# A change to a kernel

A Trainium2 kernel in Tile for eight cores. Each change is traced through the code before it is run; then its result is given, and at the end why.

## The inputs

From the reference program:

~~~python
kernel_name = 'mk_adaln_ffn_d1_seqx_r4_022e07'
_drawn_inputs = setup_float32
def setup_float32(seed: int=0):
    np.random.seed(seed)
    _w = jnp.asarray
    def _rec_inputs():
        import jax
        import jax.numpy as jnp
        _rk = jax.random.key(0)
        x = -8.015e-05 + 0.9999 * jax.random.normal(jax.random.fold_in(_rk, 1), (16, 256, 512), jnp.float32)
        _lenS = 256 - jax.random.randint(jax.random.fold_in(_rk, 7), (16,), 0, max(1, 256 // 4) + 1, jnp.int32)
        _lenS2 = 256 - jax.random.randint(jax.random.fold_in(_rk, 8), (16,), 0, max(1, 256 // 4) + 1, jnp.int32)
        cond_1024 = 0.00191187 + 0.999416 * jax.random.normal(jax.random.fold_in(_rk, 11), (16, 256), jnp.float32)
        return (x, cond_1024)
    x, cond_1024 = _rec_inputs()
    def _L0_cond_setup():
        import jax, jax.numpy as jnp
        import numpy as np
        B, N, V_DIM, Q_DIM = (64, 100, 512, 256)
        key = jax.random.key(0)
        k1, k2, k3, k4 = jax.random.split(key, 4)
        v = jax.random.normal(k1, (B, N, V_DIM), dtype=jnp.float32)
        q = jax.random.normal(k2, (B, Q_DIM), dtype=jnp.float32)
        W3 = jax.random.normal(k3, (Q_DIM, V_DIM), dtype=jnp.float32) * (1.0 / np.sqrt(Q_DIM))
        b3 = jnp.zeros((V_DIM,), dtype=jnp.float32)
        W2 = jax.random.normal(k4, (V_DIM, V_DIM), dtype=jnp.float32) * (1.0 / np.sqrt(V_DIM))
        b2 = jnp.zeros((V_DIM,), dtype=jnp.float32)
        return {'v': v, 'q': q, 'W3': W3, 'b3': b3, 'W2': W2, 'b2': b2}
    _L0_cond_all = _L0_cond_setup()
    _L0_cond_in = {k: v for k, v in _L0_cond_all.items() if k in ('W3', 'b3', 'W2', 'b2')}
    del _L0_cond_all
    def _L0_ffn_setup():
        import jax, jax.numpy as jnp
        import numpy as np
        def ternary_quantize(t, threshold, scale):
            return jnp.where(t > threshold, scale, jnp.where(t < -threshold, -scale, 0.0)).astype(t.dtype)
        key = jax.random.key(0)
        k1, k2, k3 = jax.random.split(key, 3)
        B, S, D = (4, 1024, 512)
        x = jax.random.normal(k1, (B, S, D), dtype=jnp.float32)
        weight = jax.random.normal(k2, (D, D), dtype=jnp.float32) * 0.02
        rram_variation = jax.random.normal(k3, (D, D), dtype=jnp.float32) * 0.05
        return {'x': x, 'weight': weight, 'rram_variation': rram_variation}
    _L0_ffn_all = _L0_ffn_setup()
    _L0_ffn_in = {k: v for k, v in _L0_ffn_all.items() if k in ('weight', 'rram_variation')}
    del _L0_ffn_all
    return {'x': x, 'cond_1024': cond_1024, 'L0_cond_W3': _L0_cond_in['W3'], 'L0_cond_b3': _L0_cond_in['b3'], 'L0_cond_W2': _L0_cond_in['W2'], 'L0_cond_b2': _L0_cond_in['b2'], 'L0_ffn_weight': _L0_ffn_in['weight'], 'L0_ffn_rram_variation': _L0_ffn_in['rram_variation']}
def setup_float32(seed=0):
    import zlib
    import numpy as np
    out = dict(_drawn_inputs(seed))
    spreads = {'L0_cond_b3': (0.0, 0.1), 'L0_cond_b2': (0.0, 2.0)}
    factors = {}
    for name, (base, spread) in spreads.items():
        noise = np.random.default_rng([zlib.crc32(name.encode()), seed]).standard_normal(out[name].shape)
        drawn = base * np.exp(spread * noise) if base else spread * noise
        out[name] = jnp.asarray(drawn.astype(out[name].dtype))
    for name, factor in factors.items():
        out[name] = (out[name] * factor).astype(out[name].dtype)
    return out
def setup_inputs():
    return {k: jnp.asarray(v).astype(jnp.bfloat16) for k, v in setup_float32(0).items()}
~~~

## The kernel

This version passes the check below.

~~~python
from concourse import bass, mybir
from concourse.libnrt import (
    PhysicalAddress,
    get_dma_mask_from_physical,
    logical_to_physical_core_id,
)
from concourse.masks import make_identity
BF = mybir.dt.bfloat16
F32 = mybir.dt.float32
F16 = mybir.dt.float16
ALU = mybir.AluOpType
ACT = mybir.ActivationFunctionType
ENG = mybir.EngineType
ARMS = 128
TH_W, SC_W = 0.2, 0.6
N_WARM = 5
K_ORDER = ((1, 2, 3, 0), (0, 1, 2, 3))
T0, T1, T2, T3 = (0, 0), (0, 1), (1, 0), (1, 1)
WRITES = (
    (T0, (0, 1, 1)), (T0, (1, 2, 1)), (T0, (2, 3, 1)), (T0, (4, 5, 1)), (T0, (5, 7, 1)), (T1, (0, 1, 1)),
    (T0, (3, 8, 4)), (T1, (1, 2, 1)), (T1, (2, 5, 2)), (T1, (5, 7, 1)), (T2, (0, 1, 1)), (T1, (3, 8, 4)),
    (T2, (1, 2, 1)), (T2, (2, 5, 2)), (T2, (5, 7, 1)), (T3, (0, 2, 1)), (T2, (3, 8, 4)), (T3, (4, 6, 1)),
    (T3, (2, 7, 4)), (T3, (3, 8, 4)),
)
HALVED = (1, 2, 4)
REMOTE = [w for w in WRITES if w[1] != (0, 1, 1)]
def input_shard_spec():
    chip = ("core_a", "core_b", "hbm")
    quad = ("core_b", "hbm")
    return {
        "x": (chip, None, None),
        "cond_1024": ("core_a", None),
        "L0_cond_W3": (None, quad),
        "L0_cond_b3": (quad,),
        "L0_ffn_weight": (quad, None),
        "L0_ffn_rram_variation": (quad, None),
    }
def _peers(arm):
    r = arm.logical % 8
    first = arm.logical - r
    phys = [
        logical_to_physical_core_id(first + k, arm.node_id_4, trn_type="TRN2")
        for k in range(8)
    ]
    return r, phys
def _send(cc, arm, copies):
    transfers = []
    share = 16 // len(copies)
    for n, (src, dsts) in enumerate(copies):
        mask = ((1 << share) - 1) << (share * n)
        targets = []
        for phys, ap, sem in dsts:
            mask &= get_dma_mask_from_physical(arm.pa.phys, phys)
            pa = PhysicalAddress.from_phys(phys)
            targets.append(bass.Dst(ap, rid=pa.rid, pnc=pa.pnc, write_sem=sem.sem))
        transfers.append(
            bass.RemoteDMATransfer(
                dma_engine_mask=mask, srcs=[bass.Src(src)], dsts=targets, alu_op=bass.HOSTGEN_ALU_COPY
            )
        )
    cc.remote_dma_fused(transfers)
def _sem_index(rank, tile):
    return next(n for n, (t, rs) in enumerate(REMOTE) if t == tile and rank in range(*rs))
def kernel(tc, ins, outs):
    with tc.manual_schedule(engines={ENG.PE, ENG.DVE, ENG.Activation, ENG.SP, ENG.Pool}):
        _kernel(tc, ins, outs[0])
def _kernel(tc, ins, out):
    nc = tc.nc
    out_v = out[:, :, :].rearrange("(r b) (p j) f -> b p r j f", r=8, j=2)
    with (
        tc.sbuf_pool(name="sb", bufs=1) as sb,
        tc.psum_pool(name="psx", bufs=2) as psx,
        tc.psum_pool(name="psh", bufs=4) as psh,
        tc.psum_pool(name="psy", bufs=2) as psy,
    ):
        wT = [sb.tile([128, 4, 2, 128], BF, name=f"wT{h}") for h in range(2)]
        recv = [sb.tile([128, 8, 2, 512], BF, name=f"recv{b}") for b in range(2)]
        qe = sb.tile([128, 4, 2], F32, name="qe")
        ld = _loads(nc, sb, ins)
        with tc.collective(
            replica_groups=[list(range(8))],
            shared_outs=[t[:] for t in wT + recv + [qe]],
            sems=5 + len(REMOTE),
        ) as cc:
            _body(tc, nc, cc, sb, psx, psh, psy, wT, recv, qe, ld, out_v)
def _loads(nc, sb, ins):
    x, cond = ins["x"], ins["cond_1024"]
    W3, b3 = ins["L0_cond_W3"], ins["L0_cond_b3"]
    W2, b2 = ins["L0_cond_W2"], ins["L0_cond_b2"]
    w_sb = sb.tile([128, 512], BF, name="w_sb")
    r_sb = sb.tile([128, 512], BF, name="r_sb")
    cond_sb = sb.tile([8, 256], BF, name="cond_sb")
    b3_sb = sb.tile([1, 128], BF, name="b3_sb")
    b2_sb = sb.tile([4, 128], BF, name="b2_sb")
    W3_sb = sb.tile([128, 2, 128], BF, name="W3_sb")
    x_sb = [[sb.tile([128, 512], BF, name=f"x_sb{b}_{j}") for j in range(2)] for b in range(2)]
    W2_sb = [sb.tile([128, 512], BF, name=f"W2_sb{k}") for k in range(4)]
    x_v = [x[b].rearrange("(p j) f -> j p f", j=2) for b in range(2)]
    nc.sync.dma_start(out=w_sb[:], in_=ins["L0_ffn_weight"][:, :])
    nc.scalar.dma_start(out=r_sb[:], in_=ins["L0_ffn_rram_variation"][:, :])
    nc.sync.dma_start(out=W3_sb[:], in_=W3[:, :].rearrange("(p k) d -> p k d", k=2))
    for j in range(2):
        nc.sync.dma_start(out=x_sb[0][j][:], in_=x_v[0][j])
    for k in K_ORDER[0][:3]:
        nc.sync.dma_start(out=W2_sb[k][:], in_=W2[k * 128 : (k + 1) * 128, :])
    nc.sync.dma_start(out=b2_sb[:], in_=b2[:].rearrange("(c p) -> c p", p=128))
    zero = sb.tile([128, 512], BF, name="zero")
    nc.vector.memset(zero[:], 0.0)
    nc.gpsimd.dma_start(out=cond_sb[:], in_=cond[:, :])
    nc.gpsimd.dma_start(out=b3_sb[:], in_=b3[:].unsqueeze(0))
    ident = sb.tile([128, 128], BF, name="ident")
    make_identity(nc, ident[:])
    return w_sb, r_sb, cond_sb, b3_sb, b2_sb, W3_sb, x_sb, W2_sb, ident, zero, x_v[1], W2
def _body(tc, nc, cc, sb, psx, psh, psy, wT, recv, qe, ld, out_v):
    w_sb, r_sb, cond_sb, b3_sb, b2_sb, W3_sb, x_sb, W2_sb, ident, zero, x_v1, W2 = ld
    qsem, wsem, csem, osem = cc.sems[0], cc.sems[1:3], cc.sems[3:5], cc.sems[5:]
    osb = [recv[b][:, 0, :, :] for b in range(2)]
    avg = sb.tile([128, 1], BF, name="avg")
    nc.vector.memset(avg[:], 1.0 / 256.0)
    id_w = sb.tile([128, 128], F16, name="id_w")
    id_r = sb.tile([128, 128], BF, name="id_r")
    nc.vector.tensor_scalar(id_w[:], ident[:], 0.5 * SC_W, None, ALU.mult)
    nc.vector.tensor_scalar(id_r[:], ident[:], 0.5, None, ALU.mult)
    warm = sb.tile([128, 1], F32, name="warm")
    nc.scalar.activation(warm[:], avg[:], ACT.Identity)
    pz = psh.tile([128, 512], F32, name="pz", tag="ph")
    def keep_warm(cols):
        nc.tensor.matmul(pz[:, :cols], lhsT=zero[:, :128], rhs=zero[:, :cols], start=True, stop=True)
    for _ in range(N_WARM):
        keep_warm(512)
    for _ in range(2):
        keep_warm(128)
    mine = [sb.tile([128, 2, 128], BF, name=f"mine{h}") for h in range(2)]
    tern = [sb.tile([128, 256], F16, name=f"tern{h}") for h in range(2)]
    pw = [psh.tile([128, 2, 128], F32, name=f"pw{h}", tag="ph") for h in range(2)]
    pos = [sb.tile([128, 256], F16, name=f"pos{h}") for h in range(2)]
    neg = [sb.tile([128, 256], F16, name=f"neg{h}") for h in range(2)]
    half = [w_sb[:, h * 256 : (h + 1) * 256] for h in range(2)]
    nc.vector.tensor_scalar(pos[0][:], half[0], TH_W, None, ALU.is_gt)
    nc.vector.tensor_scalar(neg[0][:], half[0], -TH_W, None, ALU.is_lt)
    nc.vector.tensor_scalar(pos[1][:], half[1], TH_W, None, ALU.is_gt)
    nc.vector.tensor_tensor(tern[0][:], pos[0][:], neg[0][:], ALU.subtract)
    nc.vector.tensor_scalar(neg[1][:], half[1], -TH_W, None, ALU.is_lt)
    def prep_ternary(h):
        for i in range(2):
            nc.tensor.matmul(
                pw[h][:, i, :], lhsT=tern[h][:, i * 128 : (i + 1) * 128], rhs=id_w[:], start=(i == 0), stop=False,
                skip_group_check=True,
            )
    def prep_rram(h):
        for i in range(2):
            nc.tensor.matmul(
                pw[h][:, i, :], lhsT=r_sb[:, (2 * h + i) * 128 : (2 * h + i + 1) * 128], rhs=id_r[:],
                start=False, stop=True, skip_group_check=True,
            )
        nc.scalar.copy(mine[h][:], pw[h][:])
    pc = psy.tile([128, 16], BF, name="pc", tag="y")
    cond_v = cond_sb[:].rearrange("b (p k) -> b k p", k=2)
    for k in range(2):
        nc.tensor.transpose(pc[:, 8 * k : 8 * k + 8], cond_v[:, k, :], ident[:8, :8])
    condT = sb.tile([128, 2, 8], BF, name="condT")
    nc.vector.tensor_copy(condT[:], pc[:].rearrange("p (k b) -> p k b", k=2))
    k = K_ORDER[0][3]
    nc.vector.memset(W2_sb[k][:, 0:1], 0.0)
    nc.sync.dma_start(out=W2_sb[k][:], in_=W2[k * 128 : (k + 1) * 128, :])
    pb3 = psy.tile([128, 1], BF, name="pb3", tag="y")
    nc.tensor.transpose(pb3[:], b3_sb[:], ident[:1, :1])
    b3T = sb.tile([128, 1], F32, name="b3T")
    nc.vector.tensor_copy(b3T[:], pb3[:])
    nc.vector.tensor_tensor(tern[1][:], pos[1][:], neg[1][:], ALU.subtract)
    prep_ternary(0)
    pq = psy.tile([128, 8], F32, name="pq", tag="y")
    for k in range(2):
        nc.tensor.matmul(pq[:], lhsT=W3_sb[:, k, :], rhs=condT[:, k, :], start=(k == 0), stop=(k == 1))
    qmine = sb.tile([128, 8], F32, name="qmine")
    prep_rram(0)
    nc.vector.tensor_scalar(qmine[:], pq[:], b3T[:], 0.0, ALU.add, ALU.max)
    nc.vector.memset(x_sb[1][0][:, 0:1], 0.0)
    nc.sync.dma_start(out=x_sb[1][0][:], in_=x_v1[0])
    def transpose_x(b, dst, j, cs):
        for c in cs:
            nc.tensor.transpose(dst[:, c, :], x_sb[b][j][:, c * 128 : (c + 1) * 128], ident[:])
    def sum_x(b):
        pm = psy.tile([128, 4], F32, name=f"pm{b}", tag="y")
        for c in range(4):
            for j in range(2):
                nc.tensor.matmul(
                    pm[:, c : c + 1], lhsT=x_sb[b][j][:, c * 128 : (c + 1) * 128],
                    rhs=avg[:], start=(j == 0), stop=(j == 1),
                )
        mean = sb.tile([128, 4], F32, name=f"mean{b}")
        nc.vector.tensor_copy(mean[:], pm[:])
        return mean
    def px_tiles():
        return [psx.tile([128, 4, 128], BF, name=f"px{j}", tag="px") for j in range(2)]
    px = [px_tiles()]
    transpose_x(0, px[0][0], 0, (1, 2, 3))
    mean = [sum_x(0)]
    prep_ternary(1)
    prep_rram(1)
    for arm in tc.SwitchCoreId([ENG.Pool], n=ARMS):
        r, phys = _peers(arm)
        q = r % 4
        quad = phys[r - q : r - q + 4]
        _send(cc, arm, [(qmine[:, 2 * i : 2 * i + 2], [(quad[i], qe[:, q, :], qsem)]) for i in range(4)])
        for h in range(2):
            dst = wT[h][:, q, :, :]
            near = [(quad[q], dst, wsem[h]), (quad[q ^ 1], dst, wsem[h])]
            far = [(quad[q ^ 2], dst, csem[h])]
            for dsts in ((near, far), (far, near))[h]:
                _send(cc, arm, [(mine[h][:], dsts)])
        for h in range(2):
            got = wT[h][:, q ^ 2, :, :]
            cc.wait_inc(csem[h], 16, acquire=[got])
            _send(cc, arm, [(got, [(quad[q ^ 1], got, wsem[h])])])
    cc.wait_inc(qsem, 16, acquire=[qe[:]])
    for h in range(2):
        cc.wait_inc(wsem[h], 48, acquire=[wT[h][:]])
    xsT = [
        [[sb.tile([128, 128], F16, name=f"xsT{b}_{c}_{j}") for j in range(2)] for c in range(4)]
        for b in range(2)
    ]
    hq = [[sb.tile([128, 2, 128], BF, name=f"hq{t}_{g}") for g in range(2)] for t in range(4)]
    th = sb.tile([128, 4], F32, name="th")
    def scale_x(b):
        px_0 = psh.tile([128, 1, 128], BF, name="px_0", tag="ph") if b == 0 else px[b][0]
        transpose_x(b, px_0, 0, (0,))
        transpose_x(b, px[b][1], 1, range(4))
        mq = sb.tile([128, 4], F32, name=f"mq{b}")
        nc.vector.tensor_tensor(mq[:], mean[b][:], qe[:, :, b], ALU.mult)
        for c in K_ORDER[0]:
            nc.vector.tensor_scalar(
                xsT[b][c][0][:], (px[b][0] if c else px_0)[:, c, :], mean[b][:, c : c + 1], qe[:, c, b : b + 1], ALU.add, ALU.mult
            )
        for c in K_ORDER[1]:
            nc.scalar.activation(
                xsT[b][c][1][:], px[b][1][:, c, :], ACT.Identity, bias=mq[:, c : c + 1], scale=qe[:, c, b : b + 1]
            )
            if (b, c) == (0, 0):
                nc.scalar.copy(x_sb[1][1][:, 0:1], zero[:, 0:1])
                nc.sync.dma_start(out=x_sb[1][1][:], in_=x_v1[1])
    ph = {}
    def gemm1(t, ks, by_k):
        b, j = divmod(t, 2)
        order = K_ORDER[t % 2]
        if 0 in ks:
            ph[t] = [psh.tile([128, 2, 128], F32, name="ph") for _ in range(2)]
        ks = [order[n] for n in ks]
        def mm(o, k):
            nc.tensor.matmul(
                ph[t][o // 2][:, o % 2, :], lhsT=W2_sb[k][:, o * 128 : (o + 1) * 128], rhs=xsT[b][k][j][:],
                start=(k == order[0] and (o % 2 == 0 or not by_k)), stop=(k == order[-1]),
                skip_group_check=True,
            )
        for k, o in [(k, o) for k in ks for o in range(4)] if by_k else [(k, o) for o in range(4) for k in ks]:
            mm(o, k)
    def quantize(t):
        for g in range(2):
            nc.vector.tensor_tensor(
                hq[t][g][:], ph[t][g][:],
                th[:, 2 * g : 2 * g + 2].unsqueeze(2).to_broadcast([128, 2, 128]), ALU.is_gt,
            )
    py = {}
    def gemm2_begin(t, on_act):
        b, j = divmod(t, 2)
        pool, tag = (psx, "px") if t == 3 else (psy, "y")
        py[t] = [pool.tile([128, 256], F32, name="py", tag=tag) for g in range(2)]
        for g in on_act:
            nc.tensor.matmul(
                py[t][g][:], lhsT=ident[:], rhs=x_sb[b][j][:, g * 256 : (g + 1) * 256], start=True, stop=False
            )
    def gemm2(t, on_act, order):
        b, j = divmod(t, 2)
        for g, k in order:
            nc.tensor.matmul(
                py[t][g][:].rearrange("p (a b) -> p a b", a=2), lhsT=hq[t][k // 2][:, k % 2, :],
                rhs=wT[k // 2][:, 2 * g : 2 * g + 2, k % 2, :],
                start=(k == 0 and g not in on_act), stop=(k == 3),
            )
            if k < 3:
                continue
            cols = slice(g * 256, (g + 1) * 256)
            if g in on_act:
                nc.scalar.copy(osb[b][:, j, cols], py[t][g][:])
            else:
                nc.vector.tensor_tensor(osb[b][:, j, cols], py[t][g][:], x_sb[b][j][:, cols], ALU.add)
    by_half = [[(g, k) for g in range(2) for k in (2 * h, 2 * h + 1)] for h in range(2)]
    by_col = [(g, k) for g in range(2) for k in range(4)]
    scale_x(0)
    gemm1(0, (0, 1), True)
    pb = psy.tile([128, 4], BF, name="pb", tag="y")
    nc.tensor.transpose(pb[:], b2_sb[:], ident[:4, :4])
    nc.vector.tensor_scalar(th[:], pb[:], -1.0 / 256.0, 0.33 / 256.0, ALU.mult, ALU.add)
    gemm1(0, (2, 3), True)
    quantize(0)
    gemm2_begin(0, (0,))
    gemm1(1, range(2), True)
    gemm2(0, (0,), by_half[0])
    gemm2(0, (0,), by_half[1])
    gemm1(1, range(2, 4), True)
    quantize(1)
    px.append(px_tiles())
    transpose_x(1, px[1][0], 0, (1, 2, 3))
    mean.append(sum_x(1))
    scale_x(1)
    for t in (1, None, 2, 3):
        if t is None:
            for u in (2, 3):
                gemm1(u, range(4), False)
                quantize(u)
            continue
        gemm2_begin(t, (1,))
        gemm2(t, (1,), by_col)
    for arm in tc.SwitchCoreId([ENG.Pool, ENG.SP], n=ARMS):
        r, phys = _peers(arm)
        if r:
            for t in range(4):
                b, j = divmod(t, 2)
                sem = osem[_sem_index(r, (b, j))]
                for cols in (slice(0, 256), slice(256, 512)) if t == 0 and r in HALVED else (slice(0, 512),):
                    _send(cc, arm, [(osb[b][:, j, cols], [(phys[0], recv[b][:, r, j, cols], sem)])])
            continue
        for (b, j), ranks in WRITES:
            senders = [s for s in range(*ranks) if s]
            if senders:
                inc = sum(get_dma_mask_from_physical(phys[s], phys[0]).bit_count() for s in senders)
                halves = 2 if (b, j) == T0 and ranks[0] in HALVED else 1
                got = recv[b][:, slice(senders[0], *ranks[1:]), j, :]
                cc.wait_inc(osem[REMOTE.index(((b, j), ranks))], inc * halves, acquire=[got])
            nc.sync.dma_start(out=out_v[b, :, slice(*ranks), j, :], in_=recv[b][:, slice(*ranks), j, :])
~~~

## The check

Each version is built for the chip and then run in the instruction-level simulator with its race detector on. The run must end, and the outputs must be finite and agree with the reference within bounds. A version can fail by a data race, a semaphore race, a deadlock, NaN or inf, wrong values, a read of memory that it has not written, or a refusal by the build. The simulator fills memory that was never written with NaN and refuses most reads of bytes that still belong to an earlier tile. Tile gives a tile its slot at its first write; tiles of one tag take their slots in the order in which the code first writes them, while other ready work may be reordered; a deadlock over slots is found when the kernel is built.

## Change 1, to the kernel above

~~~diff
--- before.py
+++ after.py
@@ -103,11 +103,11 @@
         nc.sync.dma_start(out=x_sb[0][j][:], in_=x_v[0][j])
     for k in K_ORDER[0][:3]:
         nc.sync.dma_start(out=W2_sb[k][:], in_=W2[k * 128 : (k + 1) * 128, :])
-    nc.sync.dma_start(out=b2_sb[:], in_=b2[:].rearrange("(c p) -> c p", p=128))
     zero = sb.tile([128, 512], BF, name="zero")
     nc.vector.memset(zero[:], 0.0)
     nc.gpsimd.dma_start(out=cond_sb[:], in_=cond[:, :])
     nc.gpsimd.dma_start(out=b3_sb[:], in_=b3[:].unsqueeze(0))
+    nc.gpsimd.dma_start(out=b2_sb[:], in_=b2[:].rearrange("(c p) -> c p", p=128))
     ident = sb.tile([128, 128], BF, name="ident")
     make_identity(nc, ident[:])
     return w_sb, r_sb, cond_sb, b3_sb, b2_sb, W3_sb, x_sb, W2_sb, ident, zero, x_v[1], W2
@@ -144,16 +144,16 @@
     def prep_ternary(h):
         for i in range(2):
             nc.tensor.matmul(
-                pw[h][:, i, :], lhsT=tern[h][:, i * 128 : (i + 1) * 128], rhs=id_w[:], start=(i == 0), stop=False,
+                pw[h][:, i, :], lhsT=tern[h][:, i * 128 : (i + 1) * 128], rhs=id_w[:], start=False, stop=True,
                 skip_group_check=True,
             )
+        nc.scalar.copy(mine[h][:], pw[h][:])
     def prep_rram(h):
         for i in range(2):
             nc.tensor.matmul(
                 pw[h][:, i, :], lhsT=r_sb[:, (2 * h + i) * 128 : (2 * h + i + 1) * 128], rhs=id_r[:],
-                start=False, stop=True, skip_group_check=True,
-            )
-        nc.scalar.copy(mine[h][:], pw[h][:])
+                start=(i == 0), stop=False, skip_group_check=True,
+            )
     pc = psy.tile([128, 16], BF, name="pc", tag="y")
     cond_v = cond_sb[:].rearrange("b (p k) -> b k p", k=2)
     for k in range(2):
@@ -168,15 +168,15 @@
     b3T = sb.tile([128, 1], F32, name="b3T")
     nc.vector.tensor_copy(b3T[:], pb3[:])
     nc.vector.tensor_tensor(tern[1][:], pos[1][:], neg[1][:], ALU.subtract)
+    prep_rram(0)
     prep_ternary(0)
     pq = psy.tile([128, 8], F32, name="pq", tag="y")
     for k in range(2):
         nc.tensor.matmul(pq[:], lhsT=W3_sb[:, k, :], rhs=condT[:, k, :], start=(k == 0), stop=(k == 1))
     qmine = sb.tile([128, 8], F32, name="qmine")
-    prep_rram(0)
     nc.vector.tensor_scalar(qmine[:], pq[:], b3T[:], 0.0, ALU.add, ALU.max)
-    nc.vector.memset(x_sb[1][0][:, 0:1], 0.0)
-    nc.sync.dma_start(out=x_sb[1][0][:], in_=x_v1[0])
+    prep_rram(1)
+    prep_ternary(1)
     def transpose_x(b, dst, j, cs):
         for c in cs:
             nc.tensor.transpose(dst[:, c, :], x_sb[b][j][:, c * 128 : (c + 1) * 128], ident[:])
@@ -194,10 +194,16 @@
     def px_tiles():
         return [psx.tile([128, 4, 128], BF, name=f"px{j}", tag="px") for j in range(2)]
     px = [px_tiles()]
-    transpose_x(0, px[0][0], 0, (1, 2, 3))
+    transpose_x(0, px[0][0], 0, (1,))
     mean = [sum_x(0)]
-    prep_ternary(1)
-    prep_rram(1)
+    pb = psy.tile([128, 4], BF, name="pb", tag="y")
+    nc.tensor.transpose(pb[:], b2_sb[:], ident[:4, :4])
+    th = sb.tile([128, 4], F32, name="th")
+    nc.vector.tensor_scalar(th[:], pb[:], -1.0 / 256.0, 0.33 / 256.0, ALU.mult, ALU.add)
+    transpose_x(0, px[0][0], 0, (2, 3))
+    px_0 = psh.tile([128, 1, 128], BF, name="px_0", tag="ph")
+    transpose_x(0, px_0, 0, (0,))
+    transpose_x(0, px[0][1], 1, (0, 1))
     for arm in tc.SwitchCoreId([ENG.Pool], n=ARMS):
         r, phys = _peers(arm)
         q = r % 4
@@ -221,29 +227,32 @@
         for b in range(2)
     ]
     hq = [[sb.tile([128, 2, 128], BF, name=f"hq{t}_{g}") for g in range(2)] for t in range(4)]
-    th = sb.tile([128, 4], F32, name="th")
     def scale_x(b):
-        px_0 = psh.tile([128, 1, 128], BF, name="px_0", tag="ph") if b == 0 else px[b][0]
-        transpose_x(b, px_0, 0, (0,))
-        transpose_x(b, px[b][1], 1, range(4))
         mq = sb.tile([128, 4], F32, name=f"mq{b}")
-        nc.vector.tensor_tensor(mq[:], mean[b][:], qe[:, :, b], ALU.mult)
-        for c in K_ORDER[0]:
+        on_dve = [(c, 0) for c in K_ORDER[0]]
+        on_act = [(c, 1) for c in K_ORDER[1]]
+        if b == 0:
+            on_act.insert(0, on_dve.pop())
+        for n, (c, j) in enumerate(on_dve):
             nc.vector.tensor_scalar(
-                xsT[b][c][0][:], (px[b][0] if c else px_0)[:, c, :], mean[b][:, c : c + 1], qe[:, c, b : b + 1], ALU.add, ALU.mult
-            )
-        for c in K_ORDER[1]:
+                xsT[b][c][j][:], px[b][j][:, c, :], mean[b][:, c : c + 1], qe[:, c, b : b + 1], ALU.add, ALU.mult
+            )
+            if n == 0:
+                nc.vector.tensor_tensor(mq[:], mean[b][:], qe[:, :, b], ALU.mult)
+            if (b, n) == (0, 1):
+                nc.vector.memset(x_sb[1][0][:, 0:1], 0.0)
+                for i in range(2):
+                    nc.sync.dma_start(out=x_sb[1][i][:], in_=x_v1[i])
+        for c, j in on_act:
+            src = px[b][j][:, c, :] if (b, j) != (0, 0) else px_0[:, c, :]
             nc.scalar.activation(
-                xsT[b][c][1][:], px[b][1][:, c, :], ACT.Identity, bias=mq[:, c : c + 1], scale=qe[:, c, b : b + 1]
-            )
-            if (b, c) == (0, 0):
-                nc.scalar.copy(x_sb[1][1][:, 0:1], zero[:, 0:1])
-                nc.sync.dma_start(out=x_sb[1][1][:], in_=x_v1[1])
+                xsT[b][c][j][:], src, ACT.Identity, bias=mq[:, c : c + 1], scale=qe[:, c, b : b + 1]
+            )
     ph = {}
-    def gemm1(t, ks, by_k):
+    def gemm1(t, ks, by_k, os=range(4)):
         b, j = divmod(t, 2)
         order = K_ORDER[t % 2]
-        if 0 in ks:
+        if 0 in ks and 0 in os:
             ph[t] = [psh.tile([128, 2, 128], F32, name="ph") for _ in range(2)]
         ks = [order[n] for n in ks]
         def mm(o, k):
@@ -252,13 +261,14 @@
                 start=(k == order[0] and (o % 2 == 0 or not by_k)), stop=(k == order[-1]),
                 skip_group_check=True,
             )
-        for k, o in [(k, o) for k in ks for o in range(4)] if by_k else [(k, o) for o in range(4) for k in ks]:
+        for k, o in [(k, o) for k in ks for o in os] if by_k else [(k, o) for o in os for k in ks]:
             mm(o, k)
-    def quantize(t):
-        for g in range(2):
+    def quantize(t, gs=(0, 1), width=2):
+        for o in [o for g in gs for o in range(2 * g, 2 * g + 2, width)]:
+            cut = slice(o % 2, o % 2 + width)
             nc.vector.tensor_tensor(
-                hq[t][g][:], ph[t][g][:],
-                th[:, 2 * g : 2 * g + 2].unsqueeze(2).to_broadcast([128, 2, 128]), ALU.is_gt,
+                hq[t][o // 2][:, cut, :], ph[t][o // 2][:, cut, :],
+                th[:, o : o + width].unsqueeze(2).to_broadcast([128, width, 128]), ALU.is_gt,
             )
     py = {}
     def gemm2_begin(t, on_act):
@@ -284,33 +294,35 @@
                 nc.scalar.copy(osb[b][:, j, cols], py[t][g][:])
             else:
                 nc.vector.tensor_tensor(osb[b][:, j, cols], py[t][g][:], x_sb[b][j][:, cols], ALU.add)
-    by_half = [[(g, k) for g in range(2) for k in (2 * h, 2 * h + 1)] for h in range(2)]
+    by_half = [(g, k) for h in range(2) for g in range(2) for k in (2 * h, 2 * h + 1)]
     by_col = [(g, k) for g in range(2) for k in range(4)]
+    by_row = [(g, k) for k in range(4) for g in range(2)]
     scale_x(0)
-    gemm1(0, (0, 1), True)
-    pb = psy.tile([128, 4], BF, name="pb", tag="y")
-    nc.tensor.transpose(pb[:], b2_sb[:], ident[:4, :4])
-    nc.vector.tensor_scalar(th[:], pb[:], -1.0 / 256.0, 0.33 / 256.0, ALU.mult, ALU.add)
-    gemm1(0, (2, 3), True)
-    quantize(0)
-    gemm2_begin(0, (0,))
-    gemm1(1, range(2), True)
-    gemm2(0, (0,), by_half[0])
-    gemm2(0, (0,), by_half[1])
-    gemm1(1, range(2, 4), True)
+    gemm1(0, range(4), True)
+    quantize(0, width=1)
+    transpose_x(0, px[0][1], 1, (2, 3))
+    gemm2_begin(0, (1,))
+    gemm2(0, (1,), by_row)
+    gemm1(1, range(4), True)
     quantize(1)
     px.append(px_tiles())
     transpose_x(1, px[1][0], 0, (1, 2, 3))
     mean.append(sum_x(1))
+    transpose_x(1, px[1][0], 0, (0,))
+    transpose_x(1, px[1][1], 1, range(4))
     scale_x(1)
-    for t in (1, None, 2, 3):
-        if t is None:
-            for u in (2, 3):
-                gemm1(u, range(4), False)
-                quantize(u)
-            continue
-        gemm2_begin(t, (1,))
-        gemm2(t, (1,), by_col)
+    gemm2_begin(1, (1,))
+    gemm2(1, (1,), by_col)
+    gemm1(2, range(4), False)
+    quantize(2)
+    gemm1(3, range(4), False, (0, 1))
+    quantize(3, (0,))
+    gemm2_begin(2, (1,))
+    gemm2(2, (1,), by_half)
+    gemm1(3, range(4), False, (2, 3))
+    quantize(3, (1,))
+    gemm2_begin(3, (1,))
+    gemm2(3, (1,), by_half)
     for arm in tc.SwitchCoreId([ENG.Pool, ENG.SP], n=ARMS):
         r, phys = _peers(arm)
         if r:
~~~

### Trace

1. Hunks, in order.
 - `_loads`: the `b2_sb` load moves from `nc.sync` to `nc.gpsimd`.
 - `prep_ternary`/`prep_rram`: the start/stop flags and the `mine[h]` copy change places (`pw[h]`, tag "ph").
 - Call order: rram then ternary for h=0, then h=1, now ahead of the px transposes. The gate and load of `x_sb[1][0]` leave this place.
 - Before the first switch: `pb`, `th` and `px_0` move up, and `px[0][1]` gets columns (0, 1).
 - `scale_x`: transposes leave it, (0,0) goes to ACT for b=0, the `x_sb[1][0]` load moves in, and `mq` comes one instruction later.
 - `gemm1` gains `os`; `quantize` gains `gs` and `width`.
 - Tail: tile order, `by_row`, a flat `by_half`, `on_act` (1,) for t=0, and `transpose_x(0, px[0][1], 1, (2, 3))` after `quantize(0, width=1)`.

2. Load of `b2_sb`. Shape [4,128] BF, no cast, legal on that queue. Its reader is `nc.tensor.transpose(pb[:], b2_sb[:], ...)`, and Tile makes that wait for the DMA. Closed.

3. Accumulation in `pw[h]`. A tile [128,2,128] F32 is 1024 bytes in one bank. rram i=0 has `start=True`: by the Trainium skill's PSUM page the written-bits of the whole bank × quadrants are cleared, then columns 0..127 are overwritten. rram i=1 has `start=False` and finds clear bits, so it overwrites 128..255. Ternary i=0 and i=1 find set bits and add. `nc.scalar.copy(mine[h][:], pw[h][:])` follows the ternary pair. The sum equals the old one. `tern[1]` is written by the DVE subtract before `prep_rram(0)`, so `prep_ternary(1)` has its operand. Closed for both h.

4. Tag "ph", 4 slots. First writes: pz, pw0, pw1, px_0, then ph[0] two, ph[1] two, ph[2] two, ph[3] two. ph[0] needs pz and pw0 released: the last pz matmul is long past, and pw0 is read by ACT before any later ACT work. ph[1] takes the slots of pw1 and px_0; px_0's reader is the first activation of `scale_x(0)`. ph[2] needs `quantize(0)`, and ph[3] needs `quantize(1)`, both earlier in DVE order. No cycle.

5. Tag "y", 2 slots: pc, pb3, pq, pm0, pb, py[0][1], py[0][0], pm1, py[1][1], py[1][0], py[2][1], py[2][0]. pb follows pq, whose reader `qmine` is earlier on DVE. py[0][1] follows pm0, read by the mean copy. pm1 follows the ACT copy or DVE add of py[0], both queued before `scale_x(1)`. Closed.

6. Tag "px", 2 slots: px[0][0], px[0][1], px[1][0], px[1][1], then py[3][1], py[3][0]. px[1][1] needs the last reader of px[0][1], which is in `scale_x(0)` on ACT, and also the late transposes of its columns 2 and 3, which are earlier in PE order. No slot cycle. That reader raises the next question.

7. Who writes `px[0][1]` before its reads? Writes in code order:
 - before the first switch, `transpose_x(0, px[0][1], 1, (0, 1))` gives columns 0 and 1;
 - after `gemm1(0, range(4), True)` and `quantize(0, width=1)`, `transpose_x(0, px[0][1], 1, (2, 3))` gives columns 2 and 3.

 Reads: `scale_x(0)` stands before `gemm1(0, ...)`. With b=0, `on_dve` starts as (1,0),(2,0),(3,0),(0,0); the pop moves (0,0) to the front of `on_act`, giving (0,0),(0,1),(1,1),(2,1),(3,1). Trips:
 - (0,0): `src` is `px_0[:, 0, :]`, written;
 - (0,1) and (1,1): columns 0 and 1, written;
 - (2,1): `px[0][1][:, 2, :]`, bytes 512..767 of the tile, no writer so far;
 - (3,1): bytes 768..1023, likewise.

8. Could Tile put the transposes first? Dependencies follow the traced order: a read traced before a write makes the write wait (write after read). The transposes of columns 2 and 3 are therefore held behind the two activations. Moving `gemm1(0)` changes nothing, since it uses only `xsT[0][k][0]`. Could an earlier tile have filled these bytes? px[0][1] is the second tile of the psx pool, so its slot is fresh in this kernel. They were never written, and the simulator holds NaN there. The fault is certain on all eight cores.

9. What follows downstream: `xsT[0][2][1]` and `xsT[0][3][1]` come from those bytes and feed `gemm1(1)`. `quantize(1)` compares with `is_gt`, so NaN would turn into 0 in `hq` and the output could stay finite though wrong. The late transposes are read by nothing. The defect itself is thus the unwritten read, met at the activation.

10. Other places. DVE in `scale_x(0)` reads px[0][0] columns 1, 2, 3, all written. `mq` is written at n=0 on DVE, ahead of the ACT reads in code. `x_sb[1][0]` and `x_sb[1][1]` are loaded inside `scale_x(0)`, before `transpose_x(1, ...)`; for b=1 all eight px columns are written before `scale_x(1)`. `quantize` with width 1 gives o = 0..3 with cuts (0,1),(1,2) and `th[:, o:o+1]`: right.

11. `gemm1(3, ..., (0, 1))` creates both ph[3] tiles, and the call with (2, 3) reuses them because `0 in os` is false. In `by_row`, py[0][0] starts at k=0, py[0][1] continues the identity matmul, and they lie in separate banks. The final switch is unchanged. No fault here.

12. Weighing: slots, flags and semaphores close. The one fault is step 7, certain on every schedule: ACT reads columns 2 and 3 of `px[0][1]` before anything writes them. The forecast is a failure by a read of never-written memory, with NaN on the way as the neighbouring description.

Verdict before the run: it reads memory that it has not written, or goes out of bounds (chance of passing: 3 in 100).

### Result

The version read memory that it had not written, or went out of bounds.

~~~text
concourse.bass_interp.WorkerFailure: Worker process crashed during simulation: 1 (exit code 1), 2 (exit code 1), 3 (exit code 1), 4 (exit code 1), 5 (exit code 1), 6 (exit code 1), 7 (exit code 1), 8 (exit code 1)
Worker 1 raised RuntimeError: Attempt to read data for psum tensor px1_207 (id: 8) accessed memory that's uninitialized
(The other workers' errors are in this exception's `raised`, and on stderr.)
~~~

## Why change 1 failed

Another version passed the same check. Against the failing version:

~~~diff
--- before.py
+++ after.py
@@ -203,7 +203,7 @@
     transpose_x(0, px[0][0], 0, (2, 3))
     px_0 = psh.tile([128, 1, 128], BF, name="px_0", tag="ph")
     transpose_x(0, px_0, 0, (0,))
-    transpose_x(0, px[0][1], 1, (0, 1))
+    transpose_x(0, px[0][1], 1, range(4))
     for arm in tc.SwitchCoreId([ENG.Pool], n=ARMS):
         r, phys = _peers(arm)
         q = r % 4
@@ -300,7 +300,6 @@
     scale_x(0)
     gemm1(0, range(4), True)
     quantize(0, width=1)
-    transpose_x(0, px[0][1], 1, (2, 3))
     gemm2_begin(0, (1,))
     gemm2(0, (1,), by_row)
     gemm1(1, range(4), True)
~~~

The message reports an uninitialized read of the PSUM tensor `px1_207`, the tile named `px{j}` with j=1. It is `px[0][1]`: the only other tile of that name is `px[1][1]`, and every column of it is written before `scale_x(1)`.

Before the first switch only `transpose_x(0, px[0][1], 1, (0, 1))` writes it. `scale_x(0)` then runs activations over (0,0), (0,1), (1,1), (2,1), (3,1). The last two read columns 2 and 3, bytes 512 to 1023 of each partition's 1024. Their writer, `transpose_x(0, px[0][1], 1, (2, 3))`, is traced after `quantize(0, width=1)`. The deciding rule is the language's dependency tracking: a write traced after a read waits for it, so the scheduler cannot move those transposes ahead. The slot is the second of `psx`, fresh, so the simulator finds unwritten memory. The first failing column is likely 2.

The kernel before the change was protected by `transpose_x(b, px[b][1], 1, range(4))` inside `scale_x`, ahead of the activations. The repair's `range(4)` before the switch writes all four columns first, which is a cure. Dropping the late call removes a write that nothing read.

The output on a chip would be wrong too (inferred, not run): the PSUM page of the Trainium skill says data persists from earlier kernels, with 0.0 in a fresh process. The activations would therefore compute `xsT[0][2][1]` and `xsT[0][3][1]`, which `gemm1(1)` reads, from stale or zero data.

The trace in hindsight. Step 7 decided it by listing the writers of `px[0][1]` against the five activations of `scale_x(0)`. Step 8 made it certain by write-after-read order and the fresh slot. The recount agrees: bytes 512..767 and 768..1023 are columns 2 and 3, and all eight workers failed. Step 9's "NaN would turn into 0 in `hq`" is a guess that no printed line or run supports, and nothing rested on it. The passing version keeps the reordered `pw` accumulation, the slot orders and the split `quantize` of steps 3 to 6, 10 and 11, so its pass settles those doubts for the simulator.

To carry over. When transposes are split by column and moved out of the helper that consumes them, list for each column of the tile its writer and its first reader in traced order, because Tile makes a write traced later wait for the earlier read.
